# Staged keys copied to k_tok in early and late halves, with the early key-by-value products moved ahead in the PE step and the bank table, DMA order and DVE order adjusted

A Trainium2 kernel in raw Bass, reviewed for correctness before it was run.

## The reference

~~~python
import numpy as np
import jax
import jax.numpy as jnp
def _softmax(x, axis=-1):
    return jax.nn.softmax(x, axis=axis)
def _gelu(x):
    return jax.nn.gelu(x, approximate=True)
def _silu(x):
    return jax.nn.silu(x)
def _sigmoid(x):
    return jax.nn.sigmoid(x)
def _layernorm(x, axis=-1, eps=1e-05):
    m = jnp.mean(x, axis=axis, keepdims=True)
    v = jnp.var(x, axis=axis, keepdims=True)
    return (x - m) / jnp.sqrt(v + eps)
def _scatter_add(tgt, idx, src, axis=0):
    return tgt.at[idx].add(src)
def _segment_sum(src, seg, n):
    return jax.ops.segment_sum(src, seg, n)
kernel_name = 'mk_seq_preln_d1_jaxref_r4_5ae320'
def setup_inputs(seed: int=0):
    np.random.seed(seed)
    _w = jnp.asarray
    def _L0_attn_setup():
        import jax, jax.numpy as jnp
        import numpy as np
        B, N, DIM, H, DH = (1, 512, 256, 16, 64)
        EPS = 0.001
        def _split_heads(t):
            b, n, _ = t.shape
            return t.reshape(b, n, H, DH).transpose(0, 2, 1, 3)
        key = jax.random.key(seed)
        ks = jax.random.split(key, 6)
        x = jax.random.normal(ks[0], (B, N, DIM), dtype=jnp.float32)
        scale = 1.0 / np.sqrt(DIM)
        Wq = jax.random.normal(ks[1], (DIM, H * DH), dtype=jnp.float32) * scale
        Wk = jax.random.normal(ks[2], (DIM, H * DH), dtype=jnp.float32) * scale
        Wv = jax.random.normal(ks[3], (DIM, H * DH), dtype=jnp.float32) * scale
        Wo = jax.random.normal(ks[4], (H * DH, DIM), dtype=jnp.float32) * (1.0 / np.sqrt(H * DH))
        bo = jax.random.normal(ks[5], (DIM,), dtype=jnp.float32) * 0.01
        return {'x': x, 'Wq': Wq, 'Wk': Wk, 'Wv': Wv, 'Wo': Wo, 'bo': bo}
    _L0_attn_in = _L0_attn_setup()
    def _L0_ffn_setup():
        import jax, jax.numpy as jnp
        import numpy as np
        BLOCK = 16
        _GRID = jnp.array([0.0, 0.5, 1.0, 1.5, 2.0, 3.0, 4.0, 6.0], dtype=jnp.float32)
        _MID = jnp.array([0.25, 0.75, 1.25, 1.75, 2.5, 3.5, 5.0], dtype=jnp.float32)
        def fp4_quant_dequant(x):
            shape = x.shape
            xb = x.reshape(shape[:-1] + (shape[-1] // BLOCK, BLOCK))
            scale = jnp.max(jnp.abs(xb), axis=-1, keepdims=True) / 6.0
            scale = jnp.maximum(scale, jnp.float32(1e-12))
            xn = xb / scale
            idx = jnp.searchsorted(_MID, jnp.abs(xn))
            q = _GRID[idx] * jnp.sign(xn) * scale
            return q.reshape(shape)
        def fp4_linear(x, w):
            xq = fp4_quant_dequant(x)
            wq = fp4_quant_dequant(w)
            return jnp.einsum('bsk,nk->bsn', xq, wq)
        key = jax.random.key(seed)
        k1, k2, k3, k4 = jax.random.split(key, 4)
        H, I = (256, 704)
        x = jax.random.normal(k1, (4, 1024, H), dtype=jnp.float32)
        w_gate = jax.random.normal(k2, (I, H), dtype=jnp.float32) * 0.02
        w_up = jax.random.normal(k3, (I, H), dtype=jnp.float32) * 0.02
        w_down = jax.random.normal(k4, (H, I), dtype=jnp.float32) * 0.02
        return {'x': x, 'w_gate': w_gate, 'w_up': w_up, 'w_down': w_down}
    _L0_ffn_in = _L0_ffn_setup()
    _d = {'L0_attn_x': _L0_attn_in['x'], 'L0_attn_Wq': _L0_attn_in['Wq'], 'L0_attn_Wk': _L0_attn_in['Wk'], 'L0_attn_Wv': _L0_attn_in['Wv'], 'L0_attn_Wo': _L0_attn_in['Wo'], 'L0_attn_bo': _L0_attn_in['bo'], 'L0_ffn_w_gate': _L0_ffn_in['w_gate'], 'L0_ffn_w_up': _L0_ffn_in['w_up'], 'L0_ffn_w_down': _L0_ffn_in['w_down']}
    _x0 = _d['L0_attn_x']
    _d['L0_attn_x'] = jax.random.normal(jax.random.fold_in(jax.random.key(seed), 1), (16, 512, 256), dtype=_x0.dtype)
    del _x0
    return _d
def reference(L0_attn_x, L0_attn_Wq, L0_attn_Wk, L0_attn_Wv, L0_attn_Wo, L0_attn_bo, L0_ffn_w_gate, L0_ffn_w_up, L0_ffn_w_down):
    def _L0_attn_ref(x, Wq, Wk, Wv, Wo, bo):
        import jax, jax.numpy as jnp
        import numpy as np
        B, N, DIM, H, DH = (1, 512, 256, 16, 64)
        EPS = 0.001
        def _split_heads(t):
            b, n, _ = t.shape
            return t.reshape(b, n, H, DH).transpose(0, 2, 1, 3)
        b, n, _ = x.shape
        q = _split_heads(x @ Wq)
        k = _split_heads(x @ Wk)
        v = _split_heads(x @ Wv)
        q = jax.nn.relu(q) + EPS
        k = jax.nn.relu(k) + EPS
        k_cumsum = jnp.cumsum(k, axis=2)
        context = jnp.cumsum(jnp.einsum('bhnd,bhne->bhnde', k, v), axis=2)
        D_inv = 1.0 / jnp.einsum('bhnd,bhnd->bhn', k_cumsum, q)
        attn = jnp.einsum('bhnd,bhnde,bhn->bhne', q, context, D_inv)
        attn = attn.transpose(0, 2, 1, 3).reshape(b, n, H * DH)
        return attn @ Wo + bo
    def _L0_ffn_ref(x, w_gate, w_up, w_down):
        import jax, jax.numpy as jnp
        import numpy as np
        BLOCK = 16
        _GRID = jnp.array([0.0, 0.5, 1.0, 1.5, 2.0, 3.0, 4.0, 6.0], dtype=jnp.float32)
        _MID = jnp.array([0.25, 0.75, 1.25, 1.75, 2.5, 3.5, 5.0], dtype=jnp.float32)
        def fp4_quant_dequant(x):
            shape = x.shape
            xb = x.reshape(shape[:-1] + (shape[-1] // BLOCK, BLOCK))
            scale = jnp.max(jnp.abs(xb), axis=-1, keepdims=True) / 6.0
            scale = jnp.maximum(scale, jnp.float32(1e-12))
            xn = xb / scale
            idx = jnp.searchsorted(_MID, jnp.abs(xn))
            q = _GRID[idx] * jnp.sign(xn) * scale
            return q.reshape(shape)
        def fp4_linear(x, w):
            xq = fp4_quant_dequant(x)
            wq = fp4_quant_dequant(w)
            return jnp.einsum('bsk,nk->bsn', xq, wq)
        gate = fp4_linear(x, w_gate)
        y = fp4_linear(x, w_up)
        h = jax.nn.silu(gate) * y
        return fp4_linear(h, w_down)
    x = L0_attn_x
    x = x + _L0_attn_ref(_layernorm(x, axis=-1), L0_attn_Wq, L0_attn_Wk, L0_attn_Wv, L0_attn_Wo, L0_attn_bo)
    x = x + _L0_ffn_ref(_layernorm(x, axis=-1), L0_ffn_w_gate, L0_ffn_w_up, L0_ffn_w_down)
    return x
_drawn_inputs = setup_inputs
def setup_inputs(seed=0):
    import zlib
    import numpy as np
    out = dict(_drawn_inputs(seed))
    spreads = {}
    factors = {'L0_attn_bo': 5.269}
    for name, (base, spread) in spreads.items():
        noise = np.random.default_rng([zlib.crc32(name.encode()), seed]).standard_normal(out[name].shape)
        drawn = base * np.exp(spread * noise) if base else spread * noise
        out[name] = jnp.asarray(drawn.astype(out[name].dtype))
    for name, factor in factors.items():
        out[name] = (out[name] * factor).astype(out[name].dtype)
    return out
~~~

## The kernel before

This version passed the check below.

Parts that the change does not touch are left out, as marked.

~~~python
from contextlib import ExitStack
import concourse.bass as bass
from concourse import mybir
ALU = mybir.AluOpType
ACT = mybir.ActivationFunctionType
AX = mybir.AxisListType
F32 = mybir.dt.float32
F32R = mybir.dt.float32r
I32 = mybir.dt.int32
BF16 = mybir.dt.bfloat16
P = 128
HALF = 2
FP4_BLOCK = 16
QK_EPS = 0.001
LN_EPS = 1e-5
SCALE_FLOOR = 1e-12
SQUARE_SCALE = 2.0 ** 11 / 6.0 ** 0.5
SQUARE_SHIFT = 341.0 * 2.0 ** 14
TIE_DOWN = 1.0 - 2.0 ** -22
class Banks:
    def __init__(self, table):
        self.table = table
        self.last = {}
    def take(self, pe, key, seq, sem, value):
        k = self.table[key]
        if k in self.last:
# ... lines 27 to 30 left out
    def clear(self, pe, k):
        if k in self.last:
            was, count, at = self.last.pop(k)
            pe.wait_ge(was, count(at))
def in_turn(keys, banks):
    return {key: n % banks for n, key in enumerate(keys)}
def build_program(nc, x, Wq, Wk, Wv, Wo, bo, w_gate, w_up, w_down, out):
    SEQS, N, DIM = x.shape
    INNER = Wq.shape[1]
    FFN = w_gate.shape[0]
    DH = 64
    HEADS = INNER // DH
    PAIRS = HEADS // 2
    CHUNKS = N // P
    UNITS = CHUNKS // HALF
    ALL_CHUNKS = SEQS * CHUNKS
    ALL_HALVES = SEQS * UNITS
    KD = DIM // P
    KI = INNER // P
    KF = -(-FFN // P)
    FPAD = KF * P
    FH = FFN // 2
    VW = DH + 1
    XB, HB = DIM // FP4_BLOCK, FFN // FP4_BLOCK
    PAD_BLOCKS = (FPAD - FFN) // FP4_BLOCK
    HALF_PAIRS = PAIRS // 2
    HALF_COLS = HALF_PAIRS * VW
    HQ_GROUPS = [(0, 4), (4, KF)]
    LAST_HQ_GROUPS = [(0, 2), (2, KF)]
    END = ALL_CHUNKS - 2
    LAST = ALL_CHUNKS - 1
    GROUP = 32
    GROUPS = P // GROUP
    SENT_HQ = range(1, END - 3)
    SENT_ATTN = range(CHUNKS, END)
    WARM = CHUNKS
    SENT_KEYS = [g for g in range(2 * CHUNKS, END) if g % CHUNKS < CHUNKS - 1]
    EARLY_K_UNITS = range(SENT_KEYS[0] // HALF, END // HALF)
    LATE_HQ = range(1, END - 4, 2)
# ... lines 70 to 72 left out
    with ExitStack() as ctx:
        def sb(name, shape, dt=F32):
            return ctx.enter_context(nc.sbuf_tensor(name, shape, dt))
        def sem(name):
            return ctx.enter_context(nc.semaphore(name))
# ... lines 78 to 107 left out
        attn_away = nc.dram_tensor("attn_away", (P, INNER), F32, kind="Internal").ap()
        keys_away = nc.dram_tensor("keys_away", (P, INNER), F32, kind="Internal").ap()
# ... lines 110 to 127 left out
        hq_away = nc.dram_tensor("hq_away", (P, FPAD), F32, kind="Internal").ap()
        hqT_hi, hqT_lo = sb("hqT_hi", [P, KF, P], F32R), sb("hqT_lo", [P, KF, P], F32R)
        banks_all = ctx.enter_context(nc.psum_tensor("bank", [P, 8, 512], F32))
# ... lines 131 to 143 left out
        zeroed, masked, constants_ready = sem("zeroed"), sem("masked"), sem("constants_ready")
        cleared, state_cleared = sem("cleared"), sem("state_cleared")
        x_loaded = sems("x_loaded", 2)
        ln1_stats, ln1_mean, ln1_var, ln1_rstd, ln1_shift, xn_ready = (
            sem("ln1_stats"), sem("ln1_mean"), sem("ln1_var"), sem("ln1_rstd"), sem("ln1_shift"), sem("xn_ready"))
        x_bias_ready = sem("x_bias_ready")
        xT_turned, xT_hi_ready, xT_ready = sem("xT_turned"), sem("xT_hi_ready"), sem("xT_ready")
        qk_projected, qk_relu, qk_ready = sem("qk_projected"), sem("qk_relu"), sem("qk_ready")
        v_projected, v_ready = sem("v_projected"), sem("v_ready")
        scores_done, probs_ready = sem("scores_done"), sem("probs_ready")
        kv_early_done, state_mid_ready = sem("kv_early_done"), sem("state_mid_ready")
        late_keys_done = sem("late_keys_done")
        k_turned, k_ready = sem("k_turned"), sem("k_ready")
        crossed_done = sem("crossed_done")
        key_blocks_ready, keys_sent, keys_back = sem("key_blocks_ready"), sem("keys_sent"), sem("keys_back")
        av_done, den_ready, attn_ready = sem("av_done"), sem("den_ready"), sem("attn_ready")
        kv_done, state_ready = sem("kv_done"), sem("state_ready")
        attn_turned, attnT_hi_ready, attnT_ready = sem("attn_turned"), sem("attnT_hi_ready"), sem("attnT_ready")
        wo_done, x2_ready = sem("wo_done"), sem("x2_ready")
        ln2_stats, ln2_mean, ln2_var, ln2_rstd, ln2_shift, xn2_ready = (
            sem("ln2_stats"), sem("ln2_mean"), sem("ln2_var"), sem("ln2_rstd"), sem("ln2_shift"), sem("xn2_ready"))
        x_amax_ready, x_scale_ready, x_inv_ready, x_scaled_ready = (
            sem("x_amax_ready"), sem("x_scale_ready"), sem("x_inv_ready"), sem("x_scaled_ready"))
        x_square_ready, x_round, x_grid_ready, xq_ready = (
            sem("x_square_ready"), sem("x_round"), sem("x_grid_ready"), sem("xq_ready"))
# ... lines 169 to 201 left out
        QK_ORDER = [0, 4, 2, 6, 1, 5, 3, 7]
        FIRST_QK_ORDER = [0, 2, 4, 6, 1, 3, 5, 7]
        KEYS_FIRST = [4, 5, 6, 7, 0, 2, 1, 3]
# ... lines 205 to 210 left out
        warm = {
            "x": [(0,), (), (4,), ()],
            "scores": [(1, 2), (5, 6), (5, 6), (2, 3, 4, 5)],
            "k": [(3, 4), (7, 0), (7, 0), ()],
            "xq": [(5,), (1,), (1,), (6,)],
            "v": [(6, 7), (2, 3), (2, 3), (7, 0)],
            "kv": [(0, 1), (4, 5), (4, 5), ()],
            "av": [(2, 3, 4, 5), (6, 7, 0, 1), (6, 7, 0, 1), (1, 2, 3, 4)],
            "wo": [(2,), (2,), (5,), (6,)],
            "gate_up": [(7, 0, 1, 2), (0, 1, 2, 3), (3, 4, 5, 6), (3, 4, 5, 6)],
            "late_kv": [(), (3, 4), (2, 3), (0, 1)],
            "qk": [(), (3, 4, 5, 6, 4, 5, 6, 7), (), (6, 7, 0, 1, 7, 0, 1, 2)],
            "down": [(7,), (0,), (2,), (3,)],
        }
        steady = {
            "x": [(0,), (), (7,), ()],
            "scores": [(5, 3), (3, 6), (6, 2), (2, 5, 7, 3)],
            "k": [(1, 6), (4, 7), (0, 1), ()],
            "xq": [(4,), (4,), (5,), (0,)],
            "v": [(2, 7), (5, 0), (7, 3), (6, 0)],
            "kv": [(0, 1), (3, 4), (4, 5), ()],
            "av": [(3, 4, 5, 6), (6, 7, 1, 2), (6, 7, 0, 1), (1, 2, 4, 5)],
            "gate_up": [(7, 4, 5, 0), (7, 3, 5, 2), (5, 3, 6, 4), (4, 5, 3, 7)],
            "late_kv": [(), (1, 2), (3, 4), (0, 1)],
            "qk": [(), (5, 0, 5, 6, 4, 6, 0, 1), (), (7, 3, 7, 1, 6, 1, 2, 4)],
            "wo": [(3,), (2,), (6,), (2,)],
            "down": [(1,), (5,), (2,), (7,)],
        }
        end = {
            "late_kv": [(0, 1), (6, 7)],
            "scores": [(4, 2), (4, 5, 7, 6)],
            "k": [(3, 5)],
            "xq": [(6,), (0,), (2,), (5,)],
            "kv": [(0, 1)],
            "av": [(4, 5, 2, 3), (2, 3, 5, 6)],
            "attn": [(3, 2), (6, 4)],
# ... lines 247 to 258 left out
        bank_of.update({(name, f"warm{g}", n): bank_of["av", f"warm{g}", n] for name in ("attn", "hq")
                        for g in range(WARM) for n in range(2)})
        def key_rows(pair, late):
            at = DH * ((pair >= PAIRS // 2) != late)
            return slice(at, at + DH)
# ... lines 264 to 286 left out
        GATE_UP_JOBS = len(ffn_jobs)
        ffn_jobs += [("down", r, FFN) for r in range(KD)]
        JOBS_AT = {(0, "begin"): (0,), (0, "attend"): (1,), (1, "scores"): (2,), (1, "attend"): (3,),
# ... lines 290 to 296 left out
        W_BANKS = [("xq", "warm0", 0), ("gate_up", "warm0", 0), ("xq", "warm1", 0), ("hq", "warm1", 0), ("hq", "warm1", 0), ("hq", "warm1", 0),
# ... lines 298 to 321 left out
        POOL_HQ = range(END - 3, END)
        POOL_ATTN = (END,)
# ... lines 324 to 331 left out
        def turned_hq(n):
            return n - sent_hq(n)
        hq_raw = hq[:].rearrange("p (i k c) -> p i k c", i=GROUPS, c=GROUP)
        def by_raw_hq(t):
            return t[:].rearrange("p k (i c) -> p i k c", c=GROUP)
        def sent_attn(n):
            return len(range(SENT_ATTN.start, min(max(n, SENT_ATTN.start), SENT_ATTN.stop)))
        def turned_attn(n):
            return n - sent_attn(n)
        def attn_slot(n, kt):
            return kt % 2 * (KI // 2) + kt // 2 if n in SENT_ATTN else kt
        def is_late(n):
            return n in SENT_ATTN and n != END - 1
        def down_step(n):
            return n + 3 + (n in LATE_HQ)
        attn_raw = attn[:].rearrange("p (i k c) -> p i k c", i=GROUPS, c=GROUP)
        attn_blocks = probs[:, 0:INNER].rearrange("p (a o e) -> p a o e", a=GROUPS, o=2)
        def sent_keys(n):
            return len([g for g in SENT_KEYS if g < n])
        def turned_keys(n):
            return (CHUNKS - 1) * (n // CHUNKS) + n % CHUNKS - sent_keys(n)
        key_blocks = key_stage[:].rearrange("p (j n e) -> p n j e", j=GROUPS, e=GROUP)
        staged_keys = key_stage[:].rearrange("p (a n e) -> p n a e", a=GROUPS, e=GROUP)
        def by_raw_attn(t):
            return t[:].rearrange("p k (i c) -> p i k c", c=GROUP)
        def as_rows(t, k):
            return t.rearrange("p (k n) -> p k n", k=k)
        def flat_slots(t):
            return t.rearrange("p a t -> p (a t)")
        attn_weights = [
            (probs[:, 0:INNER], wv_hi[:, 0, :], wv_lo[:, 0, :]),
            (k_tok[:], wv_hi[:, 1, :], wv_lo[:, 1, :]),
            (as_rows(flat_slots(qkT[:, 0:PAIRS, :]), KD), wqk_hi[:, :, 0:INNER], wqk_lo[:, :, 0:INNER]),
            (as_rows(flat_slots(qkT[:, PAIRS:2 * PAIRS, :]), KD), wqk_hi[:, :, INNER:], wqk_lo[:, :, INNER:]),
# ... lines 366 to 370 left out
        def _(sp):
            def load_x(u, h):
                if u >= len(x_bufs):
                    sp.wait_ge(x2_ready, HALF * (u - len(x_bufs) + 1))
                sp.dma_start(x_of(u)[:], x_halves[u]).then_inc(x_loaded[h], 16)
            load_x(0, 0)
# ... lines 377 to 381 left out
            def load_attn_weight(n):
                sp.dma_start(attn_weights[n][0], rows[n]).then_inc(attn_w_loaded[n], 16)
            def load_ffn_weight(n):
                which, j, _ = ffn_jobs[n]
# ... lines 386 to 413 left out
            def send_hq(n):
                sp.wait_ge(hq_blocks_ready, sent_hq(n) + 1)
                if sent_hq(n):
                    sp.wait_ge(hq_back, 16 * GROUPS * sent_hq(n))
                sp.dma_start(hq_away, hq_blocks[:]).then_inc(hq_sent, 16)
            def fetch_hq(n):
# ... lines 420 to 424 left out
            def send_attn(n):
                sp.wait_ge(attn_blocks_ready, sent_attn(n) + 1)
                if sent_attn(n):
                    sp.wait_ge(attn_back, 16 * GROUPS * sent_attn(n))
                to = attn_away.rearrange("p (a o e) -> p a o e", a=GROUPS, o=2)
                sp.dma_start(to[:, :, 0, :], attn_blocks[:, :, 0, :]).then_inc(attn_sent, 16)
                for half in range(2):
                    here, there = (slice(DH * k, DH * (k + 1)) for k in (half, 1 - half))
                    sp.dma_start(to[there, :, 1, :], attn_blocks[here, :, 1, :]).then_inc(attn_sent, 16)
            def fetch_attn(n):
                sp.wait_ge(attn_sent, 48 * (sent_attn(n) + 1))
                at = attn_away.rearrange("(i r) (a e) -> a r i e", r=GROUP, a=GROUPS)
                for a in range(GROUPS):
                    sp.dma_start(attn[GROUP * a:GROUP * (a + 1), :].rearrange("r (i e) -> r i e", i=GROUPS), at[a]
                                 ).then_inc(attn_back, 16)
            def send_keys(n):
                sp.wait_ge(key_blocks_ready, sent_keys(n) + 1)
                if sent_keys(n):
                    sp.wait_ge(keys_back, 16 * GROUPS * sent_keys(n))
                sp.dma_start(keys_away, key_stage[:]).then_inc(keys_sent, 16)
            def fetch_keys(n):
                sp.wait_ge(keys_sent, 16 * (sent_keys(n) + 1))
                at = keys_away.rearrange("(a r) (j e) -> j r a e", r=GROUP, j=GROUPS)
                to = key_stage[:].rearrange("p (a e) -> p a e", a=GROUPS)
                for j in range(GROUPS):
                    sp.dma_start(to[GROUP * j:GROUP * (j + 1)], at[j]).then_inc(keys_back, 16)
            def store(n):
                sp.wait_ge(out_ready, n + 1)
                sp.dma_start(out_chunks[n], x2_of(n)).then_inc(out_stored[(n + 1) % 2], 16)
            def step(b, c):
# ... lines 455 to 457 left out
                if c % 2 == 0:
                    if exists(g - 4, END - 4):
                        store(g - 4)
                    if c == 0 and g + 1 in SENT_KEYS:
                        send_keys(g + 1)
                        fetch_keys(g + 1)
                    if g in SENT_ATTN:
                        send_attn(g)
                        fetch_attn(g)
                    if g - 3 in SENT_HQ:
                        send_hq(g - 3)
                        fetch_hq(g - 3)
                else:
                    if g - 3 in SENT_HQ:
                        send_hq(g - 3)
                        fetch_hq(g - 3)
                    if g in SENT_ATTN:
                        send_attn(g)
                    if g + 1 in SENT_KEYS:
                        send_keys(g + 1)
                    if g in SENT_ATTN:
                        fetch_attn(g)
                    if g + 1 in SENT_KEYS:
                        fetch_keys(g + 1)
                    if exists(g - 4, END - 4):
                        store(g - 4)
            run_steps(step)
            for n in range(END - 4, ALL_CHUNKS):
                store(n)
            for k in range(2):
                sp.wait_ge(out_stored[k], 16 * ALL_CHUNKS // 2)
        @block.tensor
        def _(pe):
            banks = Banks(bank_of)
            def product(dst, lhs_at, rhs_at, k_tiles, first=False, last=False):
                for kt in range(k_tiles):
                    at = pe.matmul(dst, lhs_at(kt), rhs_at(kt), start=first and kt == 0,
                                   stop=last and kt == k_tiles - 1)
                return at
            def turn_x(b, c, u):
                pe.wait_ge(xn_ready, u + 1)
                k = banks.take(pe, ("x", unit_place(u, 0), 0), b, xT_ready, lambda b: 2 * (UNITS * b + c // 2 + 2) if c != "first" else 2)
                for kt in range(KD):
                    for t in range(HALF):
# ... lines 502 to 538 left out
            def project_qk(b, c, u, n0, n1):
                pe.wait_ge(xT_ready, 2 * u + 2)
                for n in range(n0, n1):
# ... lines 542 to 551 left out
                    last.then_inc(qk_projected, 1)
            def scores(b, c, g, u):
                t = c % 2
                pe.wait_ge(qk_ready, half_of_qk(u))
# ... lines 556 to 594 left out
            def turn_k(b, c, g):
                t = c % 2
                for n in range(2):
                    k = banks.take(pe, ("k", place(g), n), b, k_ready, lambda b, n=n: 2 * turned_keys(CHUNKS * b + c) + n + 1)
                    for j in range(4):
                        last = pe.transpose(turn[k][:, j, :], qkT[:, PAIRS + 4 * n + j, t * P:(t + 1) * P], ident[:])
                    last.then_inc(k_turned, 1)
            def keys_by_values(c, kv, late):
                for j in range(HALF_PAIRS):
                    for n in range(2):
                        pair = j + HALF_PAIRS * n
                        rows = key_rows(pair, late)
                        for odd in range(2):
                            at = pair * P + DH * odd
                            last = pe.matmul(bank[kv[n]][DH * odd:DH * odd + DH, j * VW:(j + 1) * VW],
                                             k_tok[rows, at:at + DH], v1[c // 2][rows, c % 2, 2 * pair + odd, :],
                                             start=j == 0, stop=True, skip_group_check=True)
                return last
            def late_keys(b, c, g):
                kv = [banks.take(pe, ("late_kv", place(g), n), b, state_ready, lambda b: (CHUNKS - 1) * b + c)
                      for n in range(2)]
                keys_by_values(c - 1, kv, True).then_inc(kv_done, 1)
            def attend(b, c, g, u, between):
                pe.wait_ge(v_ready, 4 * (u + 1))
                v = v1[c // 2]
                def early_keys():
                    pe.wait_ge(k_ready, 2 * ((CHUNKS - 1) * b + c + 1))
                    kv = [banks.take(pe, ("kv", place(g), n), b, state_mid_ready, lambda b: (CHUNKS - 1) * b + c + 1)
                          for n in range(2)]
                    keys_by_values(c, kv, False).then_inc(kv_early_done, 1)
                early_keys()
                to = [[banks.take(pe, ("av", place(g), 2 * half + odd), b, attn_ready,
                                  lambda b, half=half: 2 * (CHUNKS * b + c) + half + 1) for odd in range(2)]
                      for half in range(2)]
                def dst(pair, odd, late):
                    j = pair % HALF_PAIRS
                    return bank[to[pair // HALF_PAIRS][odd]][query_rows(pair, late), j * VW:(j + 1) * VW]
                def probs_by_values(pair, odd, late, first):
                    rows = key_rows(pair, late)
                    return pe.matmul(dst(pair, odd, late), probs[rows, probs_cols(pair, odd, late)],
                                     v[rows, c % 2, 2 * pair + odd, :], start=first and pair % HALF_PAIRS < 2,
                                     stop=False, skip_group_check=True)
                pe.wait_ge(probs_ready, 4 * g + 4)
                for first in (True, False):
                    for half in range(2):
                        if not first:
                            pe.wait_ge(late_keys_done, 2 * ((CHUNKS - 1) * b + c) + half + 1)
                        for pair in range(HALF_PAIRS * half, HALF_PAIRS * (half + 1)):
                            for odd in range(2):
                                last = probs_by_values(pair, odd, first != (half != odd), first)
                        if first:
                            last.then_inc(late_keys_done, 1)
                for late in (False, True):
                    if not late and c == 0:
                        continue
                    if late:
                        between()
                        pe.wait_ge(state_mid_ready, (CHUNKS - 1) * b + c + 1)
                    else:
                        pe.wait_ge(state_ready, (CHUNKS - 1) * b + c)
# ... lines 655 to 664 left out
            def last_attend(b, c, g, u):
                pe.wait_ge(v_ready, 4 * (u + 1))
                pe.wait_ge(state_ready, (CHUNKS - 1) * (b + 1))
                v = v1[c // 2]
# ... lines 669 to 789 left out
            def step(b, c):
# ... lines 791 to 796 left out
                turned_late = g >= WARM and c % 2 == 1
                if c % 2 == 0 and g <= WARM:
                    turn_x(b, c, u + 1)
                turn_weights(jobs_at(g, "begin"))
                if c:
                    late_keys(b, c, g)
                if c < CHUNKS - 1:
                    scores(b, c, g, u)
                    if g not in SENT_KEYS:
                        turn_k(b, c, g)
                else:
                    last_scores(b, c, g, u)
                turn_weights(jobs_at(g, "scores"))
                if gated and not turned_late:
                    turn_xq(b, c, g - 2)
                project_v(b, c, u + 1, c % 2)
                if c < CHUNKS - 1:
                    attend(b, c, g, u, between)
                else:
                    last_attend(b, c, g, u)
                if is_late(g - 1) and c % 2 == 0:
                    project_out(*divmod(g - 1, CHUNKS), g - 1)
                turn_weights(jobs_at(g, "attend"))
                if g == 2:
                    pe.wait_ge(ffn_w_ready, first_turn_of(GATE_UP_JOBS))
# ... lines 822 to 842 left out
                if g == 3:
                    pe.wait_ge(ffn_w_ready, first_turn_of(len(ffn_jobs)))
                    pe.wait_ge(down_w_stacked, KD)
                if project and WARM < g < END - 1:
# ... lines 847 to 866 left out
            FILL_BANK = 7
# ... lines 868 to 920 left out
        def _(act):
            def flat(t):
                return t.rearrange("p j t -> p (j t)")
            def evacuate_v(c, u, t, par, first=0, part=range(2)):
                for n in part:
                    act.wait_ge(v_projected, 4 * u + 2 * t + n + 1)
                    act.activation(v1[par][:, t, n * 8:n * 8 + 8, 0:DH],
                                   bank[bank_of["v", unit_place(u, t), first + n]][:].rearrange("p (h e) -> p h e", e=DH),
                                   ACT.Copy).then_inc(v_ready, 1)
            def relu_qk(c, u, n):
                m = qk_tile(u, n)
# ... lines 932 to 934 left out
            def high_x(c, u):
                act.wait_ge(xT_turned, u + 1)
                to, got = xT_hi[:].rearrange("p k h t -> p (k h) t"), turn[bank_of["x", unit_place(u, 0), 0]]
                act.activation(to[:, :, 0:P], got[:], ACT.Copy).then_inc(xT_hi_ready, 1)
                act.wait_ge(xT_hi_ready, 2 * u + 1)
                act.activation(to[:, :, P:3 * DH], to[:, :, 0:DH].bitcast(F32), ACT.Copy).then_inc(xT_hi_ready, 1)
            def high_weight(n):
                src, hi, _ = attn_weights[n]
                act.wait_ge(attn_w_loaded[n], 16)
                act.activation(hi, src, ACT.Copy).then_inc(attn_w_hi, 1)
            def high_ffn_weights(jobs):
                for job in jobs:
                    for m, (_, (hi, _), (rows, cols), part) in enumerate(ffn_turns(ffn_jobs[job])):
                        m += first_turn_of(job)
                        act.wait_ge(ffn_w_turned, m + 1)
                        act.activation(hi[:, rows, cols], part(turn[bank_of[W_BANKS[m]]]),
                                       ACT.Copy).then_inc(ffn_w_hi, 1)
            def normalize_x(u, par):
                act.wait_ge(ln1_shift, u + 1)
# ... lines 954 to 981 left out
                relu_qk("first", 0, n)
            def keys_to_tokens(b, c, n):
                g = CHUNKS * b + c
                act.wait_ge(k_turned, 2 * turned_keys(g) + n + 1)
                act.activation(k_tok[:, n * 512:(n + 1) * 512], flat(turn[bank_of["k", place(g), n]][:]),
                               ACT.Copy).then_inc(k_ready, 1)
            def staged_keys_to_tokens(b, c):
                act.wait_ge(keys_back, 16 * GROUPS * (sent_keys(CHUNKS * b + c) + 1))
                act.wait_ge(kv_early_done, (CHUNKS - 1) * b + c)
                act.wait_ge(kv_done, (CHUNKS - 1) * b + c)
                act.activation(k_tok[:].rearrange("p (n a e) -> p n a e", n=PAIRS, a=GROUPS), staged_keys, ACT.Copy
                               ).then_inc(k_ready, 2)
            def keys_by_tokens(b, c):
                if CHUNKS * b + c in SENT_KEYS:
                    staged_keys_to_tokens(b, c)
                else:
                    for n in range(2):
                        keys_to_tokens(b, c, n)
            def high_attn(n, half):
                act.wait_ge(attn_turned, 2 * turned_attn(n) + half + 1)
                act.activation(flat(attnT_hi[:, 4 * half:4 * half + 4, :]),
                               flat(turn[bank_of["attn", place(n), half]][:]), ACT.Copy).then_inc(attnT_hi_ready, 1)
            def high_sent_attn(n):
                act.wait_ge(attn_back, 16 * GROUPS * (sent_attn(n) + 1))
                act.wait_ge(wo_done, n)
                act.activation(by_raw_attn(attnT_hi), attn_raw, ACT.Copy).then_inc(attnT_hi_ready, 2)
            def high_hq(n):
                for half, (k0, k1) in enumerate(hq_groups(n)):
                    high_hq_part(n, half, k0, k1)
            def high_hq_part(n, half, k0, k1):
                act.wait_ge(hq_turned, 2 * turned_hq(n) + half + 1)
                act.activation(flat(hqT_of(n)[0][:, k0:k1, :]),
                               flat(turn[bank_of["hq", place(n + 3), half]][:, 0:k1 - k0, :]),
                               ACT.Copy).then_inc(hqT_hi_ready, 1)
            def high_sent_hq(n):
                act.wait_ge(hq_back, 16 * GROUPS * (sent_hq(n) + 1))
                act.wait_ge(down_done, n)
                act.activation(by_raw_hq(hqT_hi), hq_raw, ACT.Copy).then_inc(hqT_hi_ready, 2)
            def copy_attn(n, half):
                act.activation(raw_attn[:, half * 512:(half + 1) * 512],
                               flat(turn[bank_of["attn", place(n), half]][:]), ACT.Copy).then_inc(attn_copied, 1)
            def copy_hq(n, half):
                k0, k1 = hq_groups(n)[half]
                if n > POOL_HQ[0]:
                    act.wait_ge(hqT_ready, 2 * (n - 1) + half + 1)
                act.activation(raw_hq[:, k0 * P:k1 * P], flat(turn[bank_of["hq", place(n + 3), half]][:, 0:k1 - k0, :]),
                               ACT.Copy).then_inc(hq_copied, 1)
            def high_xq(n):
                act.wait_ge(xq_turned, n + 1)
                act.activation(flat(xqT_hi[:]), flat(turn[bank_of["xq", place(n + 2), 0]][:, 0:KD, :]),
                               ACT.Copy).then_inc(xqT_hi_ready, 1)
            def normalize_x2(n):
                act.wait_ge(ln2_shift, n + 1)
# ... lines 1035 to 1108 left out
                            high_hq(0)
                        if g == 1 and n == 6:
                            normalize_x(2, 0)
                high_ffn_weights(jobs_at(g, "out"))
                if gated and g > 2:
                    square_h(g - 2)
                if c % 2 == 1 and g > 1 and exists(u + 2, ALL_HALVES):
                    normalize_x(u + 2, c // 2)
                high_ffn_weights(jobs_at(g, "end"))
            def even_step(b, c):
                g, u = CHUNKS * b + c, UNITS * b + c // 2
                high_x(c, u + 1)
                if g - 1 in SENT_ATTN:
                    high_sent_attn(g - 1)
                if g > WARM:
                    square_h(g - 3)
                if g not in SENT_KEYS:
                    keys_by_tokens(b, c)
                high_xq(g - 2)
                if g in SENT_KEYS:
                    keys_by_tokens(b, c)
                evacuate_v(c, u + 1, 0, 1 - c // 2)
                if not is_late(g - 1):
                    normalize_x2(g - 1)
                    square_x(g - 1)
                silu_of(g - 2, 0)
                if is_late(g - 1):
                    normalize_x2(g - 1)
                silu_of(g - 2, 1)
            def odd_step(b, c):
                g, u = CHUNKS * b + c, UNITS * b + c // 2
                if c < CHUNKS - 1:
                    keys_by_tokens(b, c)
                evacuate_v(c, u + 1, 1, 1 - c // 2, part=(0,))
                if is_late(g - 2) and c == 1:
                    square_x(g - 2)
                evacuate_v(c, u + 1, 1, 1 - c // 2, part=(1,))
                high_sent_attn(g - 1)
                if is_late(g - 2) and c == 3:
                    square_x(g - 2)
                square_h(g - 3)
                high_sent_hq(g - 4)
                if u + 1 in EARLY_K_UNITS:
                    if sent_keys(g + 1):
                        act.wait_ge(key_blocks_ready, sent_keys(g + 1))
                elif c == 1:
                    act.wait_ge(av_done, 2 * (g + 1))
                relu_qk(c, u + 1, 0)
                relu_qk(c, u + 1, 1)
                high_xq(g - 2)
                relu_qk(c, u + 1, 2)
# ... lines 1160 to 1225 left out
        def _(pool):
# ... lines 1227 to 1270 left out
            def scale_h(n):
                pool.wait_ge(h_grid_ready, n + 1)
                if n == 0:
                    pool.wait_ge(ffn_w_turned, first_turn_of(len(ffn_jobs)))
                if n - 1 in SENT_HQ:
                    pool.wait_ge(hqT_hi_ready, 2 * n)
# ... lines 1277 to 1439 left out
        def _(dve):
# ... lines 1441 to 1575 left out
            def add_early(g):
                b, c = divmod(g, CHUNKS)
                got = side_by_side("kv", g, 0)
                held, mid = (t.rearrange("p (n j) e -> p n (j e)", n=2) for t in (state[:], state_mid))
                dve.wait_ge(kv_early_done, (CHUNKS - 1) * b + c + 1)
                if c == 0:
                    dve.tensor_copy(mid, got).then_inc(state_mid_ready, 1)
                else:
                    dve.tensor_tensor(mid, held, got, ALU.add).then_inc(state_mid_ready, 1)
            def add_late(g):
                b, c = divmod(g, CHUNKS)
                got = side_by_side("late_kv", g, 0)
                held, mid = (t.rearrange("p (n j) e -> p n (j e)", n=2) for t in (state[:], state_mid))
                dve.wait_ge(state_mid_ready, (CHUNKS - 1) * b + c)
                dve.wait_ge(kv_done, (CHUNKS - 1) * b + c)
                dve.tensor_tensor(held, mid, got, ALU.add).then_inc(state_ready, 1)
            def block_keys(n):
                t, u = n % HALF, n // HALF
                dve.wait_ge(qk_ready, PAIRS * u + PAIRS // 2)
                if n != SENT_KEYS[0]:
                    before = SENT_KEYS[sent_keys(n) - 1]
                    dve.wait_ge(k_ready, 2 * ((CHUNKS - 1) * (before // CHUNKS) + before % CHUNKS + 1))
                dve.transpose(key_blocks, qkT[:, PAIRS:2 * PAIRS, t * P:(t + 1) * P].rearrange(
                    "p n (j c) -> p n j c", c=GROUP)).then_inc(key_blocks_ready, 1)
            def normalize(g, half):
                got = side_by_side("av", g, 2 * half).rearrange("p o (j e) -> p o j e", e=VW)
                inv = inv_den[:, 8 * half:8 * half + 8].rearrange("p (o j a) -> p o j a", o=2, a=1)
                to = attn[:, half * 512:(half + 1) * 512].rearrange("p (j o e) -> p o j e", o=2, e=DH)
                if half == 0 and g - 1 in SENT_ATTN:
                    dve.wait_ge(attnT_ready, 2 * g)
                dve.wait_ge(av_done, 2 * g + half + 1)
                dve.reciprocal(inv, got[:, :, :, DH:VW]).then_inc(den_ready, 1)
                dve.wait_ge(den_ready, 2 * g + half + 1)
                dve.tensor_tensor(to, got[:, :, :, 0:DH], inv.broadcast_to([P, 2, HALF_PAIRS, DH]),
                                  ALU.mult).then_inc(attn_ready, 1)
            def block_attn(g):
                dve.wait_ge(attn_ready, 2 * (g + 1))
                dve.transpose(attn_blocks.rearrange("p a o (k c) -> p o k a c", c=GROUP),
                              attn[:].rearrange("p (k o a c) -> p o k a c", o=2, a=GROUPS, c=GROUP)
                              ).then_inc(attn_blocks_ready, 1)
            def low_attn(g, n):
# ... lines 1617 to 1642 left out
            def end_x(g):
                round_end(x_scaled[:], x_square[:], x_square_ready, x_round, x_grid_ready, g)
            def low_xq(g):
                low(flat(xqT_lo[:]), flat(turn[bank_of["xq", place(g + 2), 0]][:, 0:KD, :]), flat(xqT_hi[:]),
                    xqT_hi_ready, g + 1, xqT_ready)
# ... lines 1648 to 1694 left out
            def step(b, c):
# ... lines 1696 to 1748 left out
                if is_step(3):
                    dve.wait_ge(ffn_w_quantized, len(ffn_jobs))
                    begin_h(0)
                    low_ffn_weights(jobs_at(3, "project"))
# ... lines 1753 to 1780 left out
                add_x(g)
                if is_step(0):
                    quantize_end(3)
            def even_step(b, c):
                g, u = CHUNKS * b + c, UNITS * b + c // 2
                low_x(c, u + 1)
                if c:
                    add_late(g)
                mask(g, 0)
                mask(g, 1)
                if not is_late(g - 1):
                    variance(g - 1)
                low_xq(g - 2)
                if c == 0 and g + 1 in SENT_KEYS:
                    block_keys(g + 1)
                if g in SENT_KEYS:
                    add_early(g)
                    round_h(g - 3)
                else:
                    round_h(g - 3)
                    add_early(g)
                if not is_late(g - 1):
                    begin_x(g - 1)
                normalize(g, 0)
                normalize(g, 1)
                block_attn(g)
                if not is_late(g - 1):
                    end_x(g - 1)
                block_hq(g - 3)
# ... lines 1810 to 1915 left out
_INS = ["L0_attn_x", "L0_attn_Wq", "L0_attn_Wk", "L0_attn_Wv", "L0_attn_Wo", "L0_attn_bo",
        "L0_ffn_w_gate", "L0_ffn_w_up", "L0_ffn_w_down"]
def kernel(**inputs):
# ... lines 1919 to 1924 left out
    for name in _INS:
        a = _np.ascontiguousarray(inputs[name])
        arrays[f"in_{name}"] = a
        args.append(nc.dram_tensor(f"in_{name}", a.shape, _mybir.dt.from_np(a.dtype), kind="ExternalInput").ap())
    args.append(nc.dram_tensor("out", inputs["L0_attn_x"].shape, _mybir.dt.float32, kind="ExternalOutput").ap())
# ... lines 1930 to 1933 left out
~~~

## The change

The staged-key copy into `k_tok` is split by partition half, so the rows that the early key-by-value product reads no longer wait for the previous chunk's late product. Chunks with c > 0 signal their late rows through a new semaphore, `late_k_ready`. The PE can then run `early_keys` directly after the scores, filling time before `turn_xq`, `project_v` and `attend`. PSUM banks for `scores` and `late_kv`, the SP transfer order and the ACT and DVE step orders are rearranged so the early product starts sooner.

~~~diff
--- before.py
+++ after.py
@@ -152,9 +152,9 @@
         v_projected, v_ready = sem("v_projected"), sem("v_ready")
         scores_done, probs_ready = sem("scores_done"), sem("probs_ready")
         kv_early_done, state_mid_ready = sem("kv_early_done"), sem("state_mid_ready")
         late_keys_done = sem("late_keys_done")
-        k_turned, k_ready = sem("k_turned"), sem("k_ready")
+        k_turned, k_ready, late_k_ready = sem("k_turned"), sem("k_ready"), sem("late_k_ready")
         crossed_done = sem("crossed_done")
         key_blocks_ready, keys_sent, keys_back = sem("key_blocks_ready"), sem("keys_sent"), sem("keys_back")
         av_done, den_ready, attn_ready = sem("av_done"), sem("den_ready"), sem("attn_ready")
         kv_done, state_ready = sem("kv_done"), sem("state_ready")
@@ -223,16 +223,16 @@
             "down": [(7,), (0,), (2,), (3,)],
         }
         steady = {
             "x": [(0,), (), (7,), ()],
-            "scores": [(5, 3), (3, 6), (6, 2), (2, 5, 7, 3)],
+            "scores": [(5, 3), (6, 7), (6, 2), (2, 5, 7, 3)],
             "k": [(1, 6), (4, 7), (0, 1), ()],
             "xq": [(4,), (4,), (5,), (0,)],
             "v": [(2, 7), (5, 0), (7, 3), (6, 0)],
             "kv": [(0, 1), (3, 4), (4, 5), ()],
             "av": [(3, 4, 5, 6), (6, 7, 1, 2), (6, 7, 0, 1), (1, 2, 4, 5)],
             "gate_up": [(7, 4, 5, 0), (7, 3, 5, 2), (5, 3, 6, 4), (4, 5, 3, 7)],
-            "late_kv": [(), (1, 2), (3, 4), (0, 1)],
+            "late_kv": [(), (1, 2), (0, 1), (0, 1)],
             "qk": [(), (5, 0, 5, 6, 4, 6, 0, 1), (), (7, 3, 7, 1, 6, 1, 2, 4)],
             "wo": [(3,), (2,), (6,), (2,)],
             "down": [(1,), (5,), (2,), (7,)],
         }
@@ -347,8 +347,10 @@
         attn_raw = attn[:].rearrange("p (i k c) -> p i k c", i=GROUPS, c=GROUP)
         attn_blocks = probs[:, 0:INNER].rearrange("p (a o e) -> p a o e", a=GROUPS, o=2)
         def sent_keys(n):
             return len([g for g in SENT_KEYS if g < n])
+        def parted_keys(n):
+            return len([g for g in SENT_KEYS if g < n and g % CHUNKS])
         def turned_keys(n):
             return (CHUNKS - 1) * (n // CHUNKS) + n % CHUNKS - sent_keys(n)
         key_blocks = key_stage[:].rearrange("p (j n e) -> p n j e", j=GROUPS, e=GROUP)
         staged_keys = key_stage[:].rearrange("p (a n e) -> p n a e", a=GROUPS, e=GROUP)
@@ -470,16 +472,16 @@
                 else:
                     if g - 3 in SENT_HQ:
                         send_hq(g - 3)
                         fetch_hq(g - 3)
+                    if g + 1 in SENT_KEYS:
+                        send_keys(g + 1)
                     if g in SENT_ATTN:
                         send_attn(g)
                     if g + 1 in SENT_KEYS:
-                        send_keys(g + 1)
+                        fetch_keys(g + 1)
                     if g in SENT_ATTN:
                         fetch_attn(g)
-                    if g + 1 in SENT_KEYS:
-                        fetch_keys(g + 1)
                     if exists(g - 4, END - 4):
                         store(g - 4)
             run_steps(step)
             for n in range(END - 4, ALL_CHUNKS):
@@ -612,18 +614,21 @@
                 return last
             def late_keys(b, c, g):
                 kv = [banks.take(pe, ("late_kv", place(g), n), b, state_ready, lambda b: (CHUNKS - 1) * b + c)
                       for n in range(2)]
+                if g - 1 in SENT_KEYS and c > 1:
+                    pe.wait_ge(late_k_ready, 2 * parted_keys(g))
                 keys_by_values(c - 1, kv, True).then_inc(kv_done, 1)
+            def early_keys(b, c, g, u):
+                pe.wait_ge(v_ready, 4 * (u + 1))
+                pe.wait_ge(k_ready, 2 * ((CHUNKS - 1) * b + c + 1))
+                kv = [banks.take(pe, ("kv", place(g), n), b, state_mid_ready, lambda b: (CHUNKS - 1) * b + c + 1)
+                      for n in range(2)]
+                keys_by_values(c, kv, False).then_inc(kv_early_done, 1)
             def attend(b, c, g, u, between):
-                pe.wait_ge(v_ready, 4 * (u + 1))
                 v = v1[c // 2]
-                def early_keys():
-                    pe.wait_ge(k_ready, 2 * ((CHUNKS - 1) * b + c + 1))
-                    kv = [banks.take(pe, ("kv", place(g), n), b, state_mid_ready, lambda b: (CHUNKS - 1) * b + c + 1)
-                          for n in range(2)]
-                    keys_by_values(c, kv, False).then_inc(kv_early_done, 1)
-                early_keys()
+                if g not in SENT_KEYS:
+                    early_keys(b, c, g, u)
                 to = [[banks.take(pe, ("av", place(g), 2 * half + odd), b, attn_ready,
                                   lambda b, half=half: 2 * (CHUNKS * b + c) + half + 1) for odd in range(2)]
                       for half in range(2)]
                 def dst(pair, odd, late):
@@ -805,8 +810,10 @@
                     if g not in SENT_KEYS:
                         turn_k(b, c, g)
                 else:
                     last_scores(b, c, g, u)
+                if g in SENT_KEYS:
+                    early_keys(b, c, g, u)
                 turn_weights(jobs_at(g, "scores"))
                 if gated and not turned_late:
                     turn_xq(b, c, g - 2)
                 project_v(b, c, u + 1, c % 2)
@@ -990,11 +997,29 @@
                 act.wait_ge(kv_early_done, (CHUNKS - 1) * b + c)
                 act.wait_ge(kv_done, (CHUNKS - 1) * b + c)
                 act.activation(k_tok[:].rearrange("p (n a e) -> p n a e", n=PAIRS, a=GROUPS), staged_keys, ACT.Copy
                                ).then_inc(k_ready, 2)
+            def part_of_keys(late):
+                whole = k_tok[:].rearrange("p (n a e) -> p n a e", n=PAIRS, a=GROUPS)
+                for half in range(2):
+                    rows = key_rows(half * HALF_PAIRS, late)
+                    pairs = slice(half * HALF_PAIRS, (half + 1) * HALF_PAIRS)
+                    yield whole[rows, pairs], staged_keys[rows, pairs]
+            def early_staged_keys(b, c):
+                act.wait_ge(keys_back, 16 * GROUPS * (sent_keys(CHUNKS * b + c) + 1))
+                act.wait_ge(kv_early_done, (CHUNKS - 1) * b + c)
+                for to, got in part_of_keys(False):
+                    act.activation(to, got, ACT.Copy).then_inc(k_ready, 1)
+            def late_staged_keys(b, c):
+                act.wait_ge(kv_done, (CHUNKS - 1) * b + c)
+                for to, got in part_of_keys(True):
+                    act.activation(to, got, ACT.Copy).then_inc(late_k_ready, 1)
             def keys_by_tokens(b, c):
                 if CHUNKS * b + c in SENT_KEYS:
-                    staged_keys_to_tokens(b, c)
+                    if c:
+                        early_staged_keys(b, c)
+                    else:
+                        staged_keys_to_tokens(b, c)
                 else:
                     for n in range(2):
                         keys_to_tokens(b, c, n)
             def high_attn(n, half):
@@ -1117,17 +1142,19 @@
                 high_ffn_weights(jobs_at(g, "end"))
             def even_step(b, c):
                 g, u = CHUNKS * b + c, UNITS * b + c // 2
                 high_x(c, u + 1)
+                if g in SENT_KEYS:
+                    keys_by_tokens(b, c)
                 if g - 1 in SENT_ATTN:
                     high_sent_attn(g - 1)
+                if c and g in SENT_KEYS:
+                    late_staged_keys(b, c)
                 if g > WARM:
                     square_h(g - 3)
                 if g not in SENT_KEYS:
                     keys_by_tokens(b, c)
                 high_xq(g - 2)
-                if g in SENT_KEYS:
-                    keys_by_tokens(b, c)
                 evacuate_v(c, u + 1, 0, 1 - c // 2)
                 if not is_late(g - 1):
                     normalize_x2(g - 1)
                     square_x(g - 1)
@@ -1143,8 +1170,10 @@
                 if is_late(g - 2) and c == 1:
                     square_x(g - 2)
                 evacuate_v(c, u + 1, 1, 1 - c // 2, part=(1,))
                 high_sent_attn(g - 1)
+                if g in SENT_KEYS:
+                    late_staged_keys(b, c)
                 if is_late(g - 2) and c == 3:
                     square_x(g - 2)
                 square_h(g - 3)
                 high_sent_hq(g - 4)
@@ -1593,9 +1622,12 @@
                 t, u = n % HALF, n // HALF
                 dve.wait_ge(qk_ready, PAIRS * u + PAIRS // 2)
                 if n != SENT_KEYS[0]:
                     before = SENT_KEYS[sent_keys(n) - 1]
-                    dve.wait_ge(k_ready, 2 * ((CHUNKS - 1) * (before // CHUNKS) + before % CHUNKS + 1))
+                    if before % CHUNKS:
+                        dve.wait_ge(late_k_ready, 2 * parted_keys(n))
+                    else:
+                        dve.wait_ge(k_ready, 2 * ((CHUNKS - 1) * (before // CHUNKS) + before % CHUNKS + 1))
                 dve.transpose(key_blocks, qkT[:, PAIRS:2 * PAIRS, t * P:(t + 1) * P].rearrange(
                     "p n (j c) -> p n j c", c=GROUP)).then_inc(key_blocks_ready, 1)
             def normalize(g, half):
                 got = side_by_side("av", g, 2 * half).rearrange("p o (j e) -> p o j e", e=VW)
@@ -1789,11 +1821,11 @@
                 mask(g, 0)
                 mask(g, 1)
                 if not is_late(g - 1):
                     variance(g - 1)
-                low_xq(g - 2)
                 if c == 0 and g + 1 in SENT_KEYS:
                     block_keys(g + 1)
+                low_xq(g - 2)
                 if g in SENT_KEYS:
                     add_early(g)
                     round_h(g - 3)
                 else:
~~~

## The check

The check is the build for the chip, then a run in the instruction-level simulator with its race detector on. The run must end, and the outputs must be finite and agree with the reference within bounds. The ways it can end:

A. it passes
B. a data race: two accesses to the same memory (SBUF, PSUM or DRAM) that nothing orders, a PSUM bank conflict among them
C. a semaphore race: a wait that different increments can meet, or an increment or clear that is not ordered with a wait and can change what the wait sees
D. deadlock or hang: instructions wait on each other for ever, whether the build finds the cycle, the simulator stops, or the run times out
E. NaN or inf turns up in an output or on the way
F. wrong values: finite, but they differ from the reference by more than the check allows
G. a read of memory that was never written or still holds another tile's data, or an access out of bounds
H. the build refuses the kernel: no space, an operand or instruction that the hardware rules do not allow, or a check of the builder such as low-precision accumulation
I. the chip stops the program with an error

## The review, before the run

The step code in the listing fixes the step ranges: SENT_KEYS is 8, 9, 10, 12, …, 60, 61. The new PE order therefore first applies at g = 8 (c = 0), 9 (c = 1) and 10 (c = 2).

**k_tok halves: safe.**
- `key_rows` gives the early product rows 0:64 for pairs 0–3 and 64:128 for pairs 4–7. The late product takes the complement, and `part_of_keys` uses the same split.
- Early rows are overwritten after `kv_early_done >= 3b+c`, which means every earlier early product has finished.
- Late rows are overwritten after `kv_done >= 3b+c`, which means the late product of chunk c-1 has finished.

**Counts: safe.**
- `k_ready` still rises by 2 per chunk. A c = 0 chunk gets `then_inc(k_ready, 2)`, and the others get two increments of 1.
- `late_k_ready` rises by 2 for each sent chunk with c > 0. `late_keys` and `block_keys` wait for `2 * parted_keys(...)`, which includes the preceding chunk.
- At g = 62 the wait covers chunk 61. Its late copy is in `odd_step`, provided the omitted driver runs that function at 61.
- At g = 63, chunk 62 is not staged, so there is no wait.

**key_stage reuse: safe.** `block_keys` waits for the late copy. That copy follows the early one on ACT's in-order queue.

**SP order: safe.** `send_keys(g+1)` now precedes `send_attn(g)`. Nothing visible that leads to `block_keys(g+1)` needs the attention transfer of g.

**Changed banks.**
- Scores at c = 1 on (6, 7) keep clear of kv (3, 4). Bank 7 was gate_up's first bank at c = 0. `last_scores` at c = 3 already takes gate_up's first bank of c = 2 (bank 5), so this pattern existed before.
- late_kv at c = 2 on (0, 1) is adjacent, as `side_by_side` wants, and clear of kv (4, 5).

**Unchanged banks under the new PE order: the least trustworthy place.** In the steady table, c = 2 has `"kv"` = (4, 5) and `"xq"` = (5,). Both are indexed by the step: ACT reads `bank_of["xq", place(n + 2), 0]` with n = g-2. Bank 5 is shared.

Before the change, PE ran `turn_xq` first and `early_keys` later, inside `attend`. Bank 5 passed from xq to kv. DVE ran `low_xq(g - 2)` and then `add_early(g)`, which is the same order.

Now PE runs `early_keys(b, c, g, u)` and then `turn_xq(b, c, g - 2)`. DVE still runs `low_xq(g - 2)` before `add_early(g)`.

At g = 10 (b = 2, c = 2):
1. PE `early_keys` takes banks 4 and 5, with release `state_mid_ready >= 3*2+2+1 = 9`.
2. PE `turn_xq` for chunk 8 takes bank 5, so `Banks.take` makes it wait for `state_mid_ready >= 9`.
3. Only `add_early(10)` on DVE makes that ninth increment.
4. DVE is in front of it at `low_xq(8)`, which waits for `xqT_hi_ready >= 9`.
5. That comes from ACT's `high_xq(8)`, which waits for `xq_turned >= 9`.
6. That is signalled by the PE `turn_xq` of item 2.

The cycle is PE → DVE → ACT → PE. No other engine increments these semaphores in the visible code. Moving `low_xq` below `block_keys` leaves it above `add_early`, so it does not help.

The c = 0 step has kv (0, 1) and xq (4,), so g = 8 is clear. At c = 1 the xq turn comes late (`turned_late`), after `attend`, so sharing bank 4 at g = 9 is harmless. The first stop is at g = 10.

The body of `turn_xq` is omitted. If it wrote bank 5 without `take`, this cycle would not form. Every visible use of a rotating bank goes through `take`, so a hang is much likelier.

**Shapes and numerics: safe.** The copies cover the same elements with the same function on 64-partition halves. The product arithmetic is unchanged.

Chances: A 5%, B 4%, C 1%, D 87%, E 0.5%, F 1%, G 0.5%, H 1%, I 0%.

Forecast: D

## The result

The version deadlocked.

~~~text
DeadlockException: Deadlock detected!
simulate(): machine quiescent with 16 timeline(s) still parked — deadlock:
  core 0 I-21225: parked on SemWait { wait: SyncWait { sync_type: semaphore, id: 180, ant_name: Some("xq_turned"), wait_mode: sem_ge_imm, wait_value: Some(9), wait_reg: None }, receive_overhead_ns: 8 }
  core 0 I-21227: parked on DeviceAcquire { device: Engine { engine: Activation, component: WAIT_STAGE }, role: OTHER, parts: DeviceParts { mask: 65535, mode: 0 } }
  core 0 I-21229: parked on DeviceAcquire { device: Engine { engine: Activation, component: WAIT_STAGE }, role: OTHER, parts: DeviceParts { mask: 65535, mode: 0 } }
  core 0 I-21231: parked on DeviceAcquire { device: Engine { engine: Activation, component: WAIT_STAGE }, role: OTHER, parts: DeviceParts { mask: 65535, mode: 0 } }
  core 0 I-231: parked on SemWait { wait: SyncWait { sync_type: semaphore, id: 200, ant_name: Some("attn_blocks_ready"), wait_mode: sem_ge_imm, wait_value: Some(7), wait_reg: None }, receive_overhead_ns: 0 }
  core 0 I-23790: parked on SemWait { wait: SyncWait { sync_type: semaphore, id: 193, ant_name: Some("h_grid_ready"), wait_mode: sem_ge_imm, wait_value: Some(8), wait_reg: None }, receive_overhead_ns: 8 }
  core 0 I-26214: parked on SemWait { wait: SyncWait { sync_type: semaphore, id: 181, ant_name: Some("xqT_hi_ready"), wait_mode: sem_ge_imm, wait_value: Some(9), wait_reg: None }, receive_overhead_ns: 7 }
  core 0 I-26216: parked on DeviceAcquire { device: Engine { engine: DVE, component: WAIT_STAGE }, role: OTHER, parts: DeviceParts { mask: 65535, mode: 0 } }
  core 0 I-26218: parked on DeviceAcquire { device: Engine { engine: DVE, component: WAIT_STAGE }, role: OTHER, parts: DeviceParts { mask: 65535, mode: 0 } }
  core 0 I-26220: parked on DeviceAcquire { device: Engine { engine: DVE, component: WAIT_STAGE }, role: OTHER, parts: DeviceParts { mask: 65535, mode: 0 } }
  core 0 I-26222: parked on DeviceAcquire { device: Engine { engine: DVE, component: WAIT_STAGE }, role: OTHER, parts: DeviceParts { mask: 65535, mode: 0 } }
  core 0 I-4813: parked on DeviceAcquire { device: Engine { engine: PE, component: WAIT_STAGE }, role: OTHER, parts: DeviceParts { mask: 65535, mode: 0 } }
  core 0 I-4813: parked on SemWait { wait: SyncWait { sync_type: semaphore, id: 147, ant_name: Some("state_mid_ready"), wait_mode: sem_ge_imm, wait_value: Some(9), wait_reg: None }, receive_overhead_ns: 29 }
  core 0 I-4814: parked on DeviceAcquire { device: Engine { engine: PE, component: WAIT_STAGE }, role: OTHER, parts: DeviceParts { mask: 65535, mode: 0 } }
[cut]
~~~

## The repair

A later version passed the same check. Against the failing version:

~~~diff
--- before.py
+++ after.py
@@ -220,19 +220,19 @@
             "gate_up": [(7, 0, 1, 2), (0, 1, 2, 3), (3, 4, 5, 6), (3, 4, 5, 6)],
             "late_kv": [(), (3, 4), (2, 3), (0, 1)],
             "qk": [(), (3, 4, 5, 6, 4, 5, 6, 7), (), (6, 7, 0, 1, 7, 0, 1, 2)],
             "down": [(7,), (0,), (2,), (3,)],
         }
         steady = {
             "x": [(0,), (), (7,), ()],
             "scores": [(5, 3), (6, 7), (6, 2), (2, 5, 7, 3)],
             "k": [(1, 6), (4, 7), (0, 1), ()],
-            "xq": [(4,), (4,), (5,), (0,)],
+            "xq": [(4,), (4,), (1,), (0,)],
             "v": [(2, 7), (5, 0), (7, 3), (6, 0)],
             "kv": [(0, 1), (3, 4), (4, 5), ()],
             "av": [(3, 4, 5, 6), (6, 7, 1, 2), (6, 7, 0, 1), (1, 2, 4, 5)],
             "gate_up": [(7, 4, 5, 0), (7, 3, 5, 2), (5, 3, 6, 4), (4, 5, 3, 7)],
             "late_kv": [(), (1, 2), (0, 1), (0, 1)],
             "qk": [(), (5, 0, 5, 6, 4, 6, 0, 1), (), (7, 3, 7, 1, 6, 1, 2, 4)],
             "wo": [(3,), (2,), (6,), (2,)],
             "down": [(1,), (5,), (2,), (7,)],
         }
~~~

## Why

The fault is a PSUM bank shared by two products whose order on the PE was reversed while the order of their readers was kept. In `steady`, for c = 2, `"kv"` is `(4, 5)` and `"xq"` is `(5,)`.

**Before the change.** At an even step the PE ran `turn_xq(b, c, g - 2)` first. It ran `early_keys` later, as the first product inside `attend`. The DVE ran `low_xq(g - 2)` and then `add_early(g)`. Bank 5 passed from xq to kv on both engines.

**After the change.** For `g in SENT_KEYS` the PE calls `early_keys(b, c, g, u)` right after the scores, ahead of `turn_xq`. On the DVE, `low_xq(g - 2)` moved below `block_keys` but still stands above `add_early(g)`. Bank 5 now passes from kv to xq on the PE, but is still drained xq first on the DVE.

**Which trip.** `SENT_KEYS` begins at 8 and leaves out c = 3, so the first sent chunk with c = 2 is g = 10 (b = 2).
- `early_keys` takes the kv banks with release value `(CHUNKS - 1) * b + c + 1` = 3·2 + 2 + 1 = 9 on `state_mid_ready`. `add_early` runs three times per sequence. Eight increments exist once g = 9 is done, and the ninth is `add_early(10)`.
- PE: `early_keys` precedes `turn_xq` for chunk 8. The latter's claim on bank 5 fits the parked wait `state_mid_ready` ≥ 9. The other PE wait for this value in the printed code, inside `attend`, comes after `turn_xq`. The PE has not reached it, because `xq_turned` is still short of 9.
- ACT: `high_xq(8)` waits for `xq_turned` ≥ 9, which `turn_xq` for chunk 8 has not given.
- DVE: `low_xq(8)` waits for `xqT_hi_ready` ≥ 9, which `high_xq(8)` has not given. `add_early(10)` stands behind it in the DVE stream.

So the PE waits for the DVE, the DVE for ACT, and ACT for the PE. The other two named semaphores are consequences at the same step. SP waits for `attn_blocks_ready` ≥ 7, which is `send_attn(10)`, since `sent_attn(10)` is 6. `h_grid_ready` ≥ 8 is the wait in `scale_h(7)`, and `round_h(g - 3)`, which by its name gives that increment (its body is left out), follows `add_early(g)` on the DVE.

**The repair.** It changes one entry, `"xq"` at c = 2, from `(5,)` to `(1,)`. kv and xq then share no bank at that step, so `turn_xq` no longer needs `add_early`. Bank 1 belongs to `late_kv` `(0, 1)` in the same step. Its release is `state_ready`, given by `add_late(g)`, which the DVE runs before `low_xq`. That order agrees with the PE, which runs `late_keys` before `turn_xq`. `av` also uses bank 1, but later on the PE, and its reader `normalize` comes after `low_xq` on the DVE. This removes the cycle itself rather than hiding the message.

The split copy, `late_k_ready`, the moved `early_keys`, the SP order and the other bank entries are unchanged in the passing version. The new `early_keys` position starts the fault only together with the shared bank. At c = 0, kv `(0, 1)` and xq `(4,)` are disjoint. At c = 1 both use bank 4, but `turned_late` keeps `turn_xq` out of its early place.

**Not settled.** The body of `turn_xq` and the end of `Banks.take` are left out and the log is cut, so instruction I-4813 cannot be tied by text to the bank-5 claim. The wait value and the one-entry repair support that reading. Running `add_early` ahead of `low_xq` on the DVE might also break the cycle; not run.

## On a chip

A chip would hang as well: by the code, each of the three engines waits for an increment that stands behind another's wait. The Trainium skill's page "Debugging Trainium Hangs" names unsatisfiable semaphore waits as a cause of kernel hangs. No hardware run is shown.

## The review in hindsight

The review was right in letter, step and cycle. What decided it was checking the table entries that the change did not touch against the new PE order: "Bank 5 passed from xq to kv" before, and "`early_keys(b, c, g, u)` and then `turn_xq(b, c, g - 2)`" after. It then noted that "Moving `low_xq` below `block_keys` leaves it above `add_early`".

Its value of 9 for all three waits at g = 10 matches the tool's `state_mid_ready`, `xq_turned` and `xqT_hi_ready`. It also cleared c = 0 and c = 1 for the right reasons, disjoint banks and `turned_late`. It said openly that the body of `turn_xq` is left out and why a hang was likely.

## What to carry to other kernels

When a product is moved earlier in one engine's stream, list every bank it shares with the products it has passed, including table entries the change leaves alone. For each shared bank, compare the order of the writers with the order in which the draining engine reads them. If the two orders disagree, a second writer that waits for the bank to be drained waits for a drain that stands behind its own reader. Compute the release value for the first trip on which the new order applies, because earlier trips and other positions in the table may be free of the conflict.
